# A change to a kernel

A Trainium2 kernel in raw Bass. Each change is traced through the code before it is run; then its result is given, and at the end why.

## The inputs

From the reference program:

~~~python
kernel_name = 'mk_macaron_d1_jaxref_r8_190ac3'
~~~

The reference program's inputs, by name, type and shape:

~~~text
L0_attn_queries: float32 [16, 256, 128]
L0_attn_keys: float32 [1, 512, 128]
L0_attn_values: float32 [1, 512, 128]
L0_attn_Wq_w: float32 [128, 128]
L0_attn_Wq_b: float32 [128]
L0_attn_Wk_w: float32 [128, 128]
L0_attn_Wk_b: float32 [128]
L0_attn_Wv_w: float32 [128, 128]
L0_attn_Wv_b: float32 [128]
L0_ffn_ln_scale: float32 [128]
L0_ffn_ln_bias: float32 [128]
L0_ffn_gate_w: float32 [8, 128]
L0_ffn_Wg: float32 [8, 128, 256]
L0_ffn_Wu: float32 [8, 128, 256]
L0_ffn_Wd: float32 [8, 256, 128]
L0_ffn_sWg: float32 [128, 256]
L0_ffn_sWu: float32 [128, 256]
L0_ffn_sWd: float32 [256, 128]
~~~

## The kernel

This version passes the check below. Parts that the changes do not touch are left out, as marked.

~~~python
from contextlib import ExitStack
import numpy as np
import concourse.bass as bass
from concourse import mybir
F32 = mybir.dt.float32
F32R = mybir.dt.float32r
BF16 = mybir.dt.bfloat16
U32 = mybir.dt.uint32
ALU = mybir.AluOpType
ACT = mybir.ActivationFunctionType
AX = mybir.AxisListType
P = 128
NB, S, H = 16, 256, 128
KEYS, NH, DH = 512, 16, 8
NE, INTER = 8, 256
LN_EPS, TOPK_EPS = 1e-5, 1e-5
GT = 4
GTOK = GT * P
NG = NB * S // GTOK
NTOK = NG * GTOK
WCOLS = 2 * INTER + 2 * H
KB = KEYS // P
HI, HJ = 4, 4
QROWS = 96
ROW, ROW_ID, ROW_W = 144, 128, 129
TILE = 256
BLK = TILE // P
NT = (2 * NTOK + NE * (TILE - 1)) // TILE
CAP = NTOK + TILE
SLOTS = NE * CAP + TILE
NOWHERE = 1 << 20
BG = 4
NBATCH = NG // BG
BT = BG * GT
RT = 27
TB = 15
STEPS = 2 * NG + NT
DOWNS = NG + NT
RING_KINDS = ("S", "PROJ", "YT", "MT")
IN_G, IN_C, IN_K = 4 * 16, 9 * 16, 9 * 16
POOL_SETS = 7
ZRING, YRING = 8, 4
NUM_MOVES, DEN_MOVES = 16 * 8, 16 * 4
LN_VAR = 7
def build(nc, d):
    with ExitStack() as ctx:
        def sb(name, shape, dt=F32):
            return ctx.enter_context(nc.sbuf_tensor(name, shape, dt))
        def sem(name):
            return ctx.enter_context(nc.semaphore(name))
        psum = ctx.enter_context(nc.psum_tensor("psum", [P, 8, 512], F32))
        x = sb("x", [P, NG, GTOK])
        ident = sb("ident", [P, P])
        w = sb("w", [P, NE + 1, WCOLS])
        w_now = sb("w_now", [P, 3, WCOLS])
        zrow = sb("zrow", [P, 2, NG * GT, ROW])
        row_ids = sb("row_ids", [P, 2, NG * GT], U32)
        padrow = sb("padrow", [P, BLK, ROW])
        zslot = sb("zslot", [P, 4, BLK, ROW])
        zslot_T = sb("zslot_T", [P, 2, TILE])
        work = sb("work", [P, 4, GTOK])
        silu, h = work[:, 0:2, :], work[:, 2:4, :]
        yrow = sb("yrow", [P, 4, BLK, H])
        ycomb = sb("ycomb", [P, 2, 2, GTOK])
        stats = sb("stats", [P, NBATCH, BT, 6])
        ln_tmp = sb("ln_tmp", [P, NBATCH, 4, BT])
        neg_mean = sb("neg_mean", [P, NBATCH, BT])
        var = sb("var", [P, NBATCH, BT])
        var_eps = sb("var_eps", [P, NBATCH, BT])
        rstd = sb("rstd", [P, NBATCH, BT])
        shift = sb("shift", [P, NBATCH, BT])
        var2 = sb("var2", [P, NBATCH, 3, BT])
        rstd2 = sb("rstd2", [P, NBATCH, BT])
        minus_half = sb("minus_half", [P, BT])
        eps = sb("eps", [P, BT])
        gate_t = sb("gate_t", [P, NE])
        ln_scale = sb("ln_scale", [P, 1])
        ln_bias = sb("ln_bias", [P, 1])
        gate_s = sb("gate_s", [P, 2, NE])
        gate_sum = sb("gate_sum", [P, 2, NE])
        ones = sb("ones", [P, P])
        ones_b = sb("ones_b", [P, P], BF16)
        before = sb("before", [P, P], BF16)
        rev = sb("rev", [P, NE])
        base = sb("base", [P, NE])
        lower = sb("lower", [1, NE, NE])
        by_tile = sb("by_tile", [1, 16])
        tile_no = sb("tile_no", [1, NT])
        r_a, r_b, r_c, r_d, r_p = (sb(f"r_{c}", [P, BT, NE]) for c in "abcdp")
        first_e, second_e = sb("first_e", [P, BT, NE]), sb("second_e", [P, BT, NE])
        r_1, r_2, r_e2, r_sum, r_3, r_4, r_5 = (sb(f"r_{n}", [P, BT]) for n in range(7))
        chosen = sb("chosen", [P, BT, NE], BF16)
        chosen_sum = sb("chosen_sum", [P, NBATCH, NE], BF16)
        slot_f = sb("slot_f", [P, 2, BT])
        slot = sb("slot", [P, NBATCH, 2, BT], U32)
        t_n, t_nt, t_end, t_pad = (sb(f"t_{n}", [1, NE]) for n in ("n", "nt", "end", "pad"))
        t_cmp = sb("t_cmp", [1, NE, 16])
        t_le = sb("t_le", [1, NE, NE])
        t_ge, t_gx = sb("t_ge", [1, NT, NE]), sb("t_gx", [1, NT, NE])
        t_et, t_st, t_dt, t_ec, t_row = (sb(f"t_{n}", [1, NT]) for n in ("et", "st", "dt", "ec", "row"))
        table = sb("table", [1, 3, NT], U32)
        k_stack = sb("k_stack", [P, HI, HJ, KEYS], F32R)
        v_pad = sb("v_pad", [P, KB, HI, HJ, 32])
        wq_hi = sb("wq_hi", [P, HI, QROWS], F32R)
        wq_lo = sb("wq_lo", [P, HI, QROWS], F32R)
        wk = sb("wk", [P, HI, QROWS])
        wvT = sb("wvT", [P, H])
        bq = sb("bq", [QROWS, HI])
        bk = sb("bk", [QROWS, HI])
        bv = sb("bv", [P, H])
        head_ind = sb("head_ind", [P, HJ])
        q_stack = sb("q_stack", [P, HI, GTOK], F32R)
        k_parts = q_stack
        yT = sb("yT", [P, 2, GTOK], F32R)
        yT_hi, yT_lo = yT[:, 0, :], yT[:, 1, :]
        neg_max = sb("neg_max", [P, 2, GT, HJ])
        max_stage = sb("max_stage", [P, GT, P], F32R)
        probs = sb("probs", [P, 2, HJ, GTOK])
        den_c = sb("den_c", [P, GTOK // DH])
        a_stats = sb("a_stats", [P, GT, 6])
        a_tmp = sb("a_tmp", [P, 5, GT])
        a_neg_mean, a_var_eps, a_rstd, a_shift = (sb(f"a_{n}", [P, GT]) for n in ("neg_mean", "var_eps", "rstd", "shift"))
        q_fp = work[0:32, 2:4, :]
        zT = probs[:].rearrange("p a j n -> p (a j) n")
        zslot_more = probs[:].rearrange("p a j n -> p (a j n)")[:, 0:4 * BLK * ROW].rearrange("p (r b c) -> p r b c", r=4, b=BLK)
        a_z = work[:, 0, :].rearrange("p (t f) -> p t f", t=GT)
        a_zT = work[:, 1, :]
        acc_a, acc_b, num, rden = (ycomb[:, n // 2, n % 2, :] for n in range(4))
        k_fp = ycomb[0:QROWS].rearrange("p a b n -> p (a b) n")
        keysT, valuesT = (yrow[:, 2 * n:2 * n + 2].rearrange("p a b n -> p (a b n)") for n in range(2))
        v_fp = zslot[:].rearrange("p a b c -> p (a b c)")[:, 0:512].rearrange("p (k c) -> p k c", k=KB)
        wq_raw = zslot[:].rearrange("p a b c -> p (a b c)")[:, 512:512 + HI * QROWS].rearrange("p (i c) -> p i c", i=HI)
        in_g, in_c, in_k, in_pad = sem("in_gates"), sem("in_consts"), sem("in_attention"), sem("in_pad")
        in_x = [sem(f"in_x{g}") for g in range(NG)]
        in_w = [sem(f"in_w{e}") for e in range(NE + 1)]
        gates_scaled, ones_set, pool_set = sem("gates_scaled"), sem("ones_set"), sem("pool_set")
        gates_summed, sums_read = sem("gates_summed"), sem("sums_read")
        k_projected, v_projected = sem("k_projected"), sem("v_projected")
        k_ready, k_split, k_stacked = sem("k_ready"), sem("k_split"), sem("k_stacked")
        wq_rounded, wq_split, v_ready, v_padded = sem("wq_rounded"), sem("wq_split"), sem("v_ready"), sem("v_padded")
        stat_done, var_step, rstd_done, shift_done = sem("stat_done"), sem("var_step"), sem("rstd_done"), sem("shift_done")
        var2_step, rstd2_done = sem("var2_step"), sem("rstd2_done")
        z_done, z_doubled, z_turned, zT_copied = sem("z_done"), sem("z_doubled"), sem("z_turned"), sem("zT_copied")
        logits_ready, rt_step, exp_done, pos_ready = sem("logits_ready"), sem("rt_step"), sem("exp_done"), sem("pos_ready")
        counted, tab_step = sem("counted"), sem("tab_step")
        ids_placed, dispatched, padded = sem("ids_placed"), sem("dispatched"), sem("padded")
        slot_in = [sem(f"slot_in{r}") for r in range(ZRING)]
        slot_out = [sem(f"slot_out{r}") for r in range(YRING)]
        slot_turned, slot_copied, w_copied = sem("slot_turned"), sem("slot_copied"), sem("w_copied")
        gate_ready, up_ready, silu_ready, h_ready = sem("gate_ready"), sem("up_ready"), sem("silu_ready"), sem("h_ready")
        down_done, shared_added, y_scaled = sem("down_done"), sem("shared_added"), sem("y_scaled")
        comb_in, comb_half, combined = [sem(f"comb_in{r}") for r in range(2)], sem("comb_half"), sem("combined")
        ln_stat, ln_var, ln_rstd, ln_shift, ln_done = sem("ln_stat"), sem("ln_var"), sem("ln_rstd"), sem("ln_shift"), sem("ln_done")
        s_filled, s_freed = sem("s_filled"), sem("s_freed")
        m_filled, m_freed = sem("m_filled"), sem("m_freed")
        q_rounded, q_ready = sem("q_rounded"), sem("q_ready")
        y_rounded, y_split, y_added = sem("y_rounded"), sem("y_split"), sem("y_added")
        max_hi, max_lo = sem("max_hi"), sem("max_lo")
        av_done, acc_copied = sem("av_done"), sem("acc_copied")
        num_placed, den_placed = sem("num_placed"), sem("den_placed")
        recip_stored, rden_placed = sem("recip_stored"), sem("rden_placed")
        recip_done, att_done, x_attended = sem("recip_done"), sem("att_done"), sem("x_attended")
        stored = sem("stored")
        Z_BANK, G_BANK, U_BANK, Y_BANK = (0, 1), (2, 3), (4, 5), (6, 7)
        L_BANK, POS_BANK, GS_BANK, N_BANK = (6, 7), (4, 5), 2, 3
        S_BANK, ACC_BANK, M_BANK = (0, 2), 4, (6, 7, 5)
        def bank(b, rows=P):
            return psum[0:rows, b, :]
        def of_group(buf, g):
            return buf[:, bass.ds(g, 1), :].rearrange("p a n -> p (a n)")
        def token_tile(buf, tau):
            return buf[:, tau // GT, (tau % GT) * P:(tau % GT + 1) * P]
        block = ctx.enter_context(nc.Block())
        def is_first(g):
            return isinstance(g, int) and g == 0
        AV_LAG = 2
        AT_RECIP, AT_POST = 3, 8
        PER_GROUP = HI * KB
        def att_events(k, end):
            dg, r = divmod(k, HI * KB)
            i, kb = divmod(r, KB)
            u = HI * dg + i
            ahead = u + (2 if kb == KB - 1 else 1)
            m = [] if ahead >= HI * end else [("M", ahead, (kb + 1) % GT, j) for j in range(HJ)]
            out = m[:2]
            if dg + 1 < end:
                norm = {0: ("LNS", 0), 1: ("LNS", 1), 2: ("LNS", 2), 3: ("LNS", 3), 5: ("LNN", 0), 6: ("LNN", 1), 7: ("YT", 0), 8: ("YT", 1)}
                out += [(name, dg + 1, part) for name, part in [norm[r]]] if r in norm else []
            if kb == (1 if i == HI - 2 else 0) and u + 2 < HI * end:
                out += [("PROJ", u + 2)]
            out += [("AV", k - AV_LAG)]
            if kb == KB - 1 and u + 1 < HI * end:
                out += [("MT", u + 1)]
            if r % (2 * KB) == AV_LAG - 1:
                out += [("EVAC", 2 * dg + i // 2 - 1)]
            out += m[2:3] + [("SA", u, kb, 0)] + [("S", u, kb, 0)] + m[3:] + [("SA", u, kb, 1)] + [("S", u, kb, 1)]
            if r == AT_RECIP:
                out += [("RECIP", dg - 1)]
            if r == AT_POST:
                out += [("POST", dg - 1)]
            return out
        def number(events, start):
            out = []
            for ev in events:
                out.append((*ev, start) if ev[0] in RING_KINDS or ev[0] == "SA" else ev)
                start += ev[0] in RING_KINDS
            return out
        first_maxima = [("M", u, qt, j) for u in range(2) for qt in range(GT) for j in range(HJ)][:20]
        opening = [("LNS", 0, part) for part in range(4)] + [("LNN", 0, 0), ("LNN", 0, 1), ("YT", 0, 0), ("YT", 0, 1)]
        opening += [("PROJ", 0), ("PROJ", 1)] + first_maxima[:18] + [("MT", 0)] + first_maxima[18:]
        opening += [e for k in range(PER_GROUP) for e in att_events(k, NG)
                    if not (e[0] in ("AV", "EVAC", "RECIP", "POST") and e[1] < 0)]
        RING0 = sum(e[0] in RING_KINDS for e in opening)
        opening = number(opening, -RING0)
        middle = number([e for k in range(PER_GROUP, 2 * PER_GROUP) for e in att_events(k, NG)], 0)
        RING = sum(e[0] in RING_KINDS for e in middle)
        final = [e for k in range(PER_GROUP, 2 * PER_GROUP) for e in att_events(k, 2)]
        final = number(final + [("AV", 2 * PER_GROUP - n) for n in range(AV_LAG, 0, -1)] + [("EVAC", 3), ("RECIP", 1), ("POST", 1)], 0)
        RING_END = sum(e[0] in RING_KINDS for e in final)
        assert RING % 2 == 0
        def ring_uses(events):
            mt, sc = {}, {}
            for ev in opening + (events if events is not opening else []):
                if ev[0] == "MT":
                    mt[ev[1]] = ev[-1]
                if ev[0] == "S" and ev[3] == 1:
                    sc[ev[1] * KB + ev[2]] = ev[-1]
            return mt, sc
        def ring_bank(use):
            return S_BANK[(RING0 + use) % 2]
        def m_bank(r):
            def of(r):
                return M_BANK[1 if r % 64 == 63 else r % 64 % 3]
            return of(r), next((q for q in range(r - 1, -1, -1) if of(q) == of(r)), None)
        def att_windows(window):
            window[0](0, opening)
            with window[1].Fori(0, NG - 2) as g:
                window[0](g, middle)
            window[0](NG - 2, final)
        def downs_before(k):
            return k // 2 if k < 2 * NG else NG + max(0, k - 2 * NG - 1)
        def uses(ring, ph, n):
            return ph * len(range(n % ring, NT, ring)) + n // ring
        def slots_of(n):
            r = n % ZRING
            return zslot[:, r] if r < 4 else zslot_more[:, r - 4]
        @block.sync
        def _(sp):
            def load_x(g):
                sp.dma_start(x[:, g, :].rearrange("p (b n) -> p b n", b=2),
                             d["x"][2 * g:2 * g + 2].rearrange("b (p t) f -> p b (t f)", t=2)).then_inc(in_x[g], 16)
            def load(to, of, done):
                sp.dma_start(to, d[of]).then_inc(done, 16)
            def load_expert(e):
                wg, wu, wd = (d["sWg"], d["sWu"], d["sWd"]) if e == 0 else (d["Wg"][e - 1], d["Wu"][e - 1], d["Wd"][e - 1])
                sp.dma_start(w[:, e, 0:INTER], wg).then_inc(in_w[e], 16)
                sp.dma_start(w[:, e, INTER:2 * INTER], wu).then_inc(in_w[e], 16)
                sp.dma_start(w[:, e, 2 * INTER:].rearrange("p (i n) -> p i n", i=2),
                             wd.rearrange("(i p) n -> p i n", i=2)).then_inc(in_w[e], 16)
            for g in range(2):
                load_x(g)
            load(ident[:], "c_ident", in_g)
            for to, of in ((gate_t[:], "gate_t"), (ln_scale[:], "ln_scale"), (ln_bias[:], "ln_bias")):
                load(to, of, in_g)
            for g in range(2, NG):
                load_x(g)
            for to, of in ((rev[:], "c_rev"), (base[:], "c_base"), (lower[:].rearrange("p e f -> p (e f)"), "c_lower"),
                           (by_tile[:], "c_by_tile"), (tile_no[:], "c_tile_no"), (ones_b[:], "c_ones"), (before[:], "c_before"),
                           (padrow[:].rearrange("p b c -> p (b c)"), "c_pad"),
                           (row_ids[:].rearrange("p k t -> p (k t)"), "c_ids")):
                load(to, of, in_c)
            for to, of in ((wk[:].rearrange("p i c -> p (i c)"), "wk"), (keysT, "keysT"), (wvT[:], "wvT"), (valuesT, "valuesT"),
                           (wq_raw.rearrange("p i c -> p (i c)"), "wq"), (bq[:], "bq"), (bk[:], "bk"), (bv[:], "bv"),
                           (head_ind[:], "c_head")):
                load(to, of, in_k)
            load_expert(0)
            sp.wait_ge(in_c, IN_C)
            sp.dma_start(d["zd"][NE * CAP:].rearrange("(b p) c -> p b c", b=BLK), padrow[:]).then_inc(in_pad, 16)
            for e in range(1, NE + 1):
                load_expert(e)
            def ffn(ph):
                sp.wait_ge(tab_step, (ph + 1) * TB)
                for e in range(NE):
                    at = sp.value_load(table[0:1, 2, e:e + 1], min_val=0, max_val=NE * CAP - TILE)
                    sp.dma_start(d["zd"][bass.ds(at, TILE)].rearrange("(b p) c -> p b c", b=BLK), padrow[:]).then_inc(padded, 16)
                sp.wait_ge(padded, (ph + 1) * NE * 16)
                sp.wait_ge(in_pad, 16)
                sp.wait_ge(dispatched, (ph + 1) * 2 * NG * GT * 16)
                if ph == 0:
                    sp.wait_ge(v_padded, HI)
                    sp.wait_ge(wq_split, 1)
                for n in range(NT):
                    at = sp.value_load(table[0:1, 0, n:n + 1], min_val=0, max_val=NE * CAP)
                    if n >= ZRING:
                        sp.wait_ge(slot_out[n % YRING], (uses(YRING, ph, n - ZRING) + 1) * BLK * 16)
                    elif n % ZRING >= 4:
                        sp.wait_ge(up_ready, ph * STEPS + 2 * NG)
                    sp.dma_start(slots_of(n), d["zd"][bass.ds(at, TILE)].rearrange("(b p) c -> p b c", b=BLK)).then_inc(slot_in[n % ZRING], 16)
                for r in range(YRING):
                    sp.wait_ge(slot_out[r], uses(YRING, ph + 1, r) * BLK * 16)
                for g in range(NG):
                    if g >= 2:
                        sp.wait_ge(combined, ph * NG + g - 1)
                    for k in range(2):
                        sp.dma_start(ycomb[:, g % 2, k, :],
                                     d["yd"][(k * NG + g) * GTOK:(k * NG + g + 1) * GTOK].rearrange("(p t) f -> p (t f)", t=GT)
                                     ).then_inc(comb_in[g % 2], 16)
            half = 2 * DH
            def place(g):
                if not is_first(g):
                    sp.wait_ge(x_attended, g)
                for n, of in ((0, acc_a), (1, acc_b)):
                    sp.wait_ge(acc_copied, 2 * g + (n + 1))
                    for i in range(2):
                        to = (2 * n + i) * HJ * DH
                        sp.dma_start(den_c[to:to + HJ * DH, :],
                                     of[half + DH * i:P:2 * half, :]).then_inc(den_placed, 16)
                    for j in range(HJ):
                        sp.dma_start(num[32 * j + n * half:32 * j + (n + 1) * half, :],
                                     of[32 * j:32 * j + half, :]).then_inc(num_placed, 16)
                sp.wait_ge(recip_done, g + 1)
                sp.dma_start(d["recip"].rearrange("i j (e f) -> (i j e) f", e=DH), den_c[:]).then_inc(recip_stored, 16)
                sp.wait_ge(recip_stored, g * 16 + 16)
                for j in range(HJ):
                    sp.dma_start(rden[32 * j:32 * j + 32, :],
                                 d["recip"][:, j, :].unsqueeze(1).broadcast_to([HI, DH, GTOK])).then_inc(rden_placed, 16)
            ffn(0)
            place(0)
            with sp.Fori(1, NG) as g:
                place(g)
            sp.wait_ge(x_attended, NG)
            ffn(1)
            for g in range(NG):
                sp.wait_ge(combined, NG + g + 1)
                for b in range(2):
                    sp.dma_start(d["out"][2 * g + b].rearrange("(p t) f -> p (t f)", t=2),
                                 x[:, g, b * S:(b + 1) * S]).then_inc(stored, 16)
            sp.wait_ge(stored, 16 * NB)
        @block.tensor
        def _(pe):
            mm = nc.tensor.matmul
            def turn(out, in_):
                return nc.tensor.transpose(out, in_, ident[:])
            def three(out, wh, wl, mh, ml, start, stop):
                mm(out, wh, mh, start=start, stop=False)
                mm(out, wh, ml, start=False, stop=False)
                return mm(out, wl, mh, start=False, stop=stop)
            pe.wait_ge(in_g, IN_G)
            pe.wait_ge(ones_set, 1)
            pe.wait_ge(gates_scaled, 2)
            mm(psum[:, GS_BANK, 0:2 * NE], ones[:], gate_s[:].rearrange("p a e -> p (a e)"),
               start=True, stop=True).then_inc(gates_summed, 1)
            def prepare(ph):
                def turn_z(b):
                    for g in range(BG * b, BG * b + BG):
                        pe.wait_ge(z_done, ph * NG + g + 1)
                        if g >= 2:
                            pe.wait_ge(zT_copied, ph * NG + g - 1)
                        for t in range(GT):
                            last = turn(psum[:, Z_BANK[g % 2], t * P:(t + 1) * P], zrow[:, 0, g * GT + t, 0:H])
                        last.then_inc(z_turned, 1)
                def logits(b):
                    pe.wait_ge(zT_copied, ph * NG + BG * (b + 1))
                    for t in range(BT):
                        last = mm(psum[:, L_BANK[b], t * NE:(t + 1) * NE],
                                  zT[:, BG * b + t // GT, (t % GT) * P:(t % GT + 1) * P], gate_s[:, 0, :], start=True, stop=True)
                    last.then_inc(logits_ready, 1)
                def positions(b):
                    n = ph * NBATCH + b
                    pe.wait_ge(rt_step, n * RT + 15)
                    out = psum[:, POS_BANK[b], 0:BT * NE]
                    mm(out, before[:], chosen[:].rearrange("p t e -> p (t e)"), start=True, stop=False)
                    for t in range(b):
                        mm(out.rearrange("p (t e) -> p t e", e=NE), ones_b[:],
                           chosen_sum[:, t, :].unsqueeze(1).broadcast_to([P, BT, NE]), start=False, stop=False)
                    for t in range(BT - 1):
                        last = mm(out[:, (t + 1) * NE:].rearrange("p (t e) -> p t e", e=NE), ones_b[:],
                                  chosen[:, t, :].unsqueeze(1).broadcast_to([P, BT - 1 - t, NE]), start=False, stop=t == BT - 2)
                    last.then_inc(pos_ready, 1)
                def count():
                    for b in range(NBATCH):
                        last = mm(psum[:, N_BANK, 0:NE], ones_b[:], chosen_sum[:, b, :], start=b == 0, stop=b == NBATCH - 1)
                    last.then_inc(counted, 1)
# ... lines 384 to 394 left out
            def project_keys():
                pe.wait_ge(in_k, IN_K)
                for i in range(HI):
                    if i > 0:
                        pe.wait_ge(k_ready, 2 * i)
                    mm(bank(G_BANK[0], QROWS), wk[:, i, :], keysT, start=True, stop=True).then_inc(k_projected, 1)
                pe.wait_ge(k_ready, 2 * HI)
                for kb in range(KB):
                    last = mm(psum[:, G_BANK[0], kb * H:(kb + 1) * H], valuesT[:, kb * P:(kb + 1) * P], wvT[:],
                              start=True, stop=True)
                last.then_inc(v_projected, 1)
# ... lines 406 to 436 left out
                def down_shared(g):
                    pe.wait_ge(h_ready, s0 + 2 * g + 2)
                    if g >= 2:
                        pe.wait_ge(shared_added, ph * NG + g - 1)
                    for t in range(GT):
                        for i in range(2):
                            last = mm(psum[:, Y_BANK[g % 2], t * H:(t + 1) * H], h[:, i, t * P:(t + 1) * P],
                                      w[:, 0, 2 * INTER + i * H:2 * INTER + (i + 1) * H], start=i == 0, stop=i == 1)
                    last.then_inc(down_done, 1)
                def turn_slots(n):
                    pe.wait_ge(slot_in[n % ZRING], (uses(ZRING, ph, n) + 1) * 16)
                    if n >= 2:
                        pe.wait_ge(slot_copied, ph * NT + n - 1)
                    for b in range(BLK):
                        last = turn(psum[:, Z_BANK[n % 2], b * P:(b + 1) * P], slots_of(n)[:, b, 0:H])
                    last.then_inc(slot_turned, 1)
# ... lines 453 to 480 left out
            def attend(g0, events):
                mt_use, s_use = ring_uses(events)
                def claim(use):
                    if use >= 2 - RING0:
                        pe.wait_ge(s_freed, g0 * RING + (RING0 + use - 1))
                    return ring_bank(use)
                for ev in events:
# ... lines 488 to 499 left out
                    elif kind == "M":
# ... lines 501 to 505 left out
                        b, prior = m_bank(r)
                        if prior is not None:
                            pe.wait_ge(m_freed, g0 * 64 + (prior + 1))
                        mm(bank(b), q_stack[0:QROWS, i, qt * P:(qt + 1) * P], k_stack[0:QROWS, i, j, :],
# ... lines 510 to 555 left out
        def _(act):
            def prepare(ph):
                def copy_zT(b):
                    for g in range(BG * b, BG * b + BG):
                        act.wait_ge(z_turned, ph * NG + g + 1)
                        nc.scalar.copy(zT[:, g, :], bank(Z_BANK[g % 2])).then_inc(zT_copied, 1)
                def double_z(b):
                    act.wait_ge(z_done, ph * NG + BG * (b + 1))
                    nc.scalar.copy(zrow[:, 1, BT * b:BT * (b + 1), 0:H], zrow[:, 0, BT * b:BT * (b + 1), 0:H]).then_inc(z_doubled, 1)
                def exps(b):
                    n = ph * NBATCH + b
                    act.wait_ge(rt_step, n * RT + 4)
                    nc.scalar.activation(r_p[:], r_d[:], ACT.Exp).then_inc(exp_done, 1)
                    act.wait_ge(rt_step, n * RT + 9)
                    nc.scalar.activation(r_e2[:], r_2[:], ACT.Exp).then_inc(exp_done, 1)
# ... lines 571 to 576 left out
            def keys_and_values():
                act.wait_ge(in_k, IN_K)
                act.wait_ge(k_split, 1)
                for i in range(HI):
                    act.wait_ge(k_projected, i + 1)
                    nc.scalar.activation(k_fp[:, i, :], bank(G_BANK[0], QROWS), ACT.Relu, bias=bk[:, i:i + 1]).then_inc(k_ready, 1)
                    nc.scalar.activation(k_parts[0:QROWS, i, :], bank(G_BANK[0], QROWS), ACT.Relu, bias=bk[:, i:i + 1]).then_inc(k_ready, 1)
            def stack_keys():
                act.wait_ge(v_ready, 1)
                act.wait_ge(pool_set, POOL_SETS)
                v_heads = v_fp.rearrange("p k (j i c) -> p k i j c", i=HI, j=HJ)
                for i in range(HI):
                    c = DH * (i % 2)
                    nc.scalar.activation(v_pad[:, :, i, :, c:c + DH], v_heads[:, :, i, :, :], ACT.Relu).then_inc(v_padded, 1)
                act.wait_ge(k_split, HI + 1)
                for i in range(HI):
                    for j in range(HJ):
                        nc.scalar.activation(k_stack[:, i, j, :], k_parts[:, i, :].bitcast(F32), ACT.Copy,
                                             scale=head_ind[:, j:j + 1]).then_inc(k_stacked, 1)
            def ffn(ph):
                s0, d0 = ph * STEPS, ph * DOWNS
                def gate(k):
                    act.wait_ge(gate_ready, s0 + k + 1)
                    if k >= 2:
                        act.wait_ge(h_ready, s0 + k - 1)
                    nc.scalar.activation(silu[:, k % 2, :], bank(G_BANK[k % 2]), ACT.Silu).then_inc(silu_ready, 1)
                def copy_slots(n):
                    act.wait_ge(slot_turned, ph * NT + n + 1)
                    if n >= 2:
                        act.wait_ge(up_ready, s0 + 2 * NG + n - 1)
                    nc.scalar.copy(zslot_T[:, n % 2, :], psum[:, Z_BANK[n % 2], 0:TILE]).then_inc(slot_copied, 1)
                def scale_y(n):
                    act.wait_ge(down_done, d0 + NG + n + 1)
                    if n >= 4 or ph:
                        act.wait_ge(slot_out[n % YRING], uses(YRING, ph, n) * BLK * 16)
                    for b in range(BLK):
                        last = nc.scalar.activation(yrow[:, n % YRING, b, :], psum[:, Y_BANK[n % 2], b * H:(b + 1) * H], ACT.Copy,
                                                    scale=slots_of(n)[:, b, ROW_W:ROW_W + 1])
                    last.then_inc(y_scaled, 1)
# ... lines 616 to 626 left out
            def normalise(g, half):
                for t in (2 * half, 2 * half + 1):
                    last = nc.scalar.activation(a_z[:, t, :], of_group(x, g)[:, t * H:(t + 1) * H], ACT.Identity,
                                                bias=a_shift[:, t:t + 1], scale=a_rstd[:, t:t + 1])
                if half == 1:
                    last.then_inc(ln_done, 1)
# ... lines 633 to 688 left out
        def _(dve):
# ... lines 690 to 692 left out
            def spread(v, n):
                return v.unsqueeze(2).broadcast_to([*v.shape, n])
            nc.vector.memset(ones[:], 1.0).then_inc(ones_set, 1)
            def prepare(ph):
                def moments(b):
                    for t in range(BT):
                        g = BG * b + t // GT
                        if t % GT == 0:
                            if ph == 0:
                                dve.wait_ge(in_x[g], 16)
                            else:
                                dve.wait_ge(x_attended, g + 1)
                        nc.vector.bn_stats(stats[:, b, t, :], token_tile(x, BT * b + t)).then_inc(stat_done, 1)
                def variance(b):
# ... lines 707 to 713 left out
                    dve.wait_ge(var_step, n * LN_VAR + 3)
                    ts(neg_mean[:, b, :], total, -0.5, None, ALU.mult).then_inc(var_step, 1)
                    stt(out=apart2, in0=apart, scalar=0.25, in1=apart, op0=ALU.mult, op1=ALU.mult).then_inc(var_step, 1)
                    dve.wait_ge(var_step, n * LN_VAR + 5)
                    stt(out=var[:, b, :], in0=m2, scalar=1.0 / H, in1=apart2, op0=ALU.mult, op1=ALU.add).then_inc(var_step, 1)
                    dve.wait_ge(var_step, n * LN_VAR + 6)
                    ts(var_eps[:, b, :], var[:, b, :], LN_EPS, None, ALU.add).then_inc(var_step, 1)
                def normalise(b):
                    n = ph * NBATCH + b
                    for g in range(BG * b, BG * b + BG):
                        dve.wait_ge(shift_done, n * BG + g % BG + 1)
                        for t in range(GT):
                            c = (g % BG) * GT + t
                            last = ts(zrow[:, 0, g * GT + t, 0:H], token_tile(x, g * GT + t), rstd[:, b, c:c + 1], shift[:, b, c:c + 1],
                                      ALU.mult, ALU.add)
                        last.then_inc(z_done, 1)
                def route(b, part):
# ... lines 731 to 733 left out
                    def done(ins):
                        ins.then_inc(rt_step, 1)
                    def after(step):
                        dve.wait_ge(rt_step, n * RT + step)
# ... lines 738 to 770 left out
                    else:
# ... lines 772 to 775 left out
                        after(17)
                        done(ts(r_4[:], r_3[:], 1.0, None, ALU.add))
                        after(18)
                        done(nc.vector.reciprocal(r_5[:], r_4[:]))
                        after(19)
                        done(ts(zrow[:, 0, tiles, ROW_W], r_5[:], 0.5, None, ALU.mult))
                        after(20)
                        done(tt(zrow[:, 1, tiles, ROW_W], zrow[:, 0, tiles, ROW_W], r_e2[:], ALU.mult))
                        dve.wait_ge(pos_ready, n + 1)
                        done(tt(r_a[:], psum[:, POS_BANK[b], 0:BT * NE].rearrange("p (t e) -> p t e", e=NE),
# ... lines 786 to 795 left out
                def tabulate():
                    def done(ins):
                        ins.then_inc(tab_step, 1)
                    def after(step):
                        dve.wait_ge(tab_step, ph * TB + step)
# ... lines 801 to 819 left out
                    done(tt(t_dt[:], tile_no[:], t_st[:], ALU.subtract))
                    done(ts(t_ec[:], t_et[:], float(CAP), None, ALU.mult))
                    after(11)
                    done(stt(out=t_row[:], in0=t_dt[:], scalar=float(TILE), in1=t_ec[:], op0=ALU.mult, op1=ALU.add))
                    after(12)
                    done(ts(table[:, 0, :], t_row[:], float(NE * CAP), None, ALU.min))
                    done(ts(table[:, 1, :], t_et[:], float(NE - 1), 1.0, ALU.min, ALU.add))
                    done(tt(table[:, 2, 0:NE], t_n[:], base[0:1, :], ALU.add))
                moments(0)
                variance(0)
                if ph == 0:
                    dve.wait_ge(in_g, IN_G)
                    ts(gate_s[:, 0, :], gate_t[:], ln_scale[:], None, ALU.mult).then_inc(gates_scaled, 1)
                    ts(gate_s[:, 1, :], gate_t[:], ln_bias[:], None, ALU.mult).then_inc(gates_scaled, 1)
                    dve.wait_ge(gates_summed, 1)
                    cp(gate_sum[:].rearrange("p a e -> p (a e)"), psum[:, GS_BANK, 0:2 * NE]).then_inc(sums_read, 1)
# ... lines 836 to 847 left out
            def split_keys():
                for i in range(HI):
                    dve.wait_ge(k_ready, 2 * i + 2)
                    tt(k_parts[32:64, i, :], k_fp[32:64, i, :], k_parts[32:64, i, :].bitcast(F32), ALU.subtract).then_inc(k_split, 1)
                dve.wait_ge(in_k, IN_K)
                dve.wait_ge(v_projected, 1)
                tt(v_fp, bank(G_BANK[0]).rearrange("p (k c) -> p k c", k=KB), bv[:].unsqueeze(1).broadcast_to([P, KB, H]),
                   ALU.add).then_inc(v_ready, 1)
                cp(wq_hi[:], wq_raw).then_inc(wq_rounded, 1)
                dve.wait_ge(wq_rounded, 1)
                tt(wq_lo[:], wq_raw, wq_hi[:].bitcast(F32), ALU.subtract).then_inc(wq_split, 1)
            def ffn(ph):
                s0, d0 = ph * STEPS, ph * DOWNS
                def product(k):
                    dve.wait_ge(up_ready, s0 + k + 1)
                    dve.wait_ge(silu_ready, s0 + k + 1)
                    if downs_before(k):
                        dve.wait_ge(down_done, d0 + downs_before(k))
                    tt(h[:, k % 2, :], silu[:, k % 2, :], bank(U_BANK[k % 2]), ALU.mult).then_inc(h_ready, 1)
                def add_shared(g):
                    dve.wait_ge(down_done, d0 + g + 1)
                    stt(out=x[:, g, :], in0=bank(Y_BANK[g % 2]), scalar=0.5, in1=x[:, g, :], op0=ALU.mult, op1=ALU.add).then_inc(shared_added, 1)
                def copy_weights(n):
                    if ph == 0:
                        for e in range(1, NE + 1) if n == 0 else ():
                            dve.wait_ge(in_w[e], 48)
                    e = dve.value_load(table[0:1, 1, n:n + 1], min_val=1, max_val=NE)
                    if n >= 3:
                        dve.wait_ge(down_done, d0 + NG + n - 2)
                    cp(w_now[:, n % 3, :].unsqueeze(1), w[:, bass.ds(e, 1), :]).then_inc(w_copied, 1)
# ... lines 878 to 897 left out
            def a_moments(rows, tiles):
                for t in tiles:
                    nc.vector.bn_stats(a_stats[:, t, :], rows[:, t * H:(t + 1) * H]).then_inc(ln_stat, 1)
            def a_variance(n, part):
                mean_e, mean_o, m2_e, m2_o = (a_stats[:, :, c] for c in (1, 4, 2, 5))
                total, apart, apart2, m2, v = (a_tmp[:, c, :] for c in range(5))
                if part == 0:
                    dve.wait_ge(ln_stat, n * GT + GT)
                    tt(total, mean_e, mean_o, ALU.add).then_inc(ln_var, 1)
                    tt(apart, mean_e, mean_o, ALU.subtract).then_inc(ln_var, 1)
                    tt(m2, m2_e, m2_o, ALU.add).then_inc(ln_var, 1)
                    dve.wait_ge(ln_var, n * LN_VAR + 3)
                    ts(a_neg_mean[:], total, -0.5, None, ALU.mult).then_inc(ln_var, 1)
                    stt(out=apart2, in0=apart, scalar=0.25, in1=apart, op0=ALU.mult, op1=ALU.mult).then_inc(ln_var, 1)
                    ts(v, m2, 1.0 / H, LN_EPS, ALU.mult, ALU.add).then_inc(ln_var, 1)
                else:
                    dve.wait_ge(ln_var, n * LN_VAR + 6)
                    tt(a_var_eps[:], v, apart2, ALU.add).then_inc(ln_var, 1)
            def reciprocals(g):
                dve.wait_ge(den_placed, g * DEN_MOVES + DEN_MOVES)
                nc.vector.reciprocal(den_c[:], den_c[:]).then_inc(recip_done, 1)
            def attend(g0, events):
                mt_use, _ = ring_uses(events)
                for ev in events:
                    kind = ev[0]
                    if kind == "M":
                        _, u, qt, j = ev
                        r = 16 * u + 4 * qt + j
                        dve.wait_ge(m_filled, g0 * 64 + (r + 1))
                        b, _ = m_bank(r)
                        reduce(neg_max[:, u % 2, qt, j:j + 1], bank(b), AX.X, ALU.max, negate=True).then_inc(m_freed, 1)
                        if qt == GT - 1 and j == HJ - 1:
                            dve.wait_ge(m_freed, g0 * 64 + 16 * (u + 1))
                            if u >= 1:
                                dve.wait_ge(s_filled, g0 * RING + (RING0 + mt_use[u - 1] + 1))
                            cp(max_stage[:, :, QROWS:QROWS + HJ], neg_max[:, u % 2]).then_inc(max_hi, 1)
                            dve.wait_ge(max_hi, g0 * HI + (u + 1))
                            tt(max_stage[:, :, QROWS + HJ:QROWS + 2 * HJ], neg_max[:, u % 2],
                               max_stage[:, :, QROWS:QROWS + HJ].bitcast(F32), ALU.subtract).then_inc(max_lo, 1)
                    elif kind == "LNS":
                        _, dg, part = ev
                        if part < 2:
                            a_moments(of_group(x, g0 + dg), (2 * part, 2 * part + 1))
                        else:
                            a_variance(g0 + dg, part - 2)
                    elif kind == "RECIP":
                        reciprocals(g0 + ev[1])
            prepare(0)
            split_keys()
            ffn(0)
            dve.wait_ge(combined, NG)
            dve.wait_ge(pool_set, POOL_SETS)
            att_windows((attend, dve))
            prepare(1)
            ffn(1)
        @block.gpsimd
        def _(pool):
            nc.gpsimd.memset(minus_half[:], -0.5).then_inc(pool_set, 1)
            nc.gpsimd.memset(eps[:], LN_EPS).then_inc(pool_set, 1)
            nc.gpsimd.memset(zrow[:, :, :, ROW_W + 1:], 0.0).then_inc(pool_set, 1)
            pool.wait_ge(pool_set, 3)
            def set_up():
                nc.gpsimd.memset(max_stage[:].bitcast(F32), 0.0).then_inc(pool_set, 1)
                nc.gpsimd.memset(v_pad[:], 0.0).then_inc(pool_set, 1)
                pool.wait_ge(pool_set, 5)
                for i in range(2):
                    c = 2 * DH + DH * i
                    nc.gpsimd.memset(v_pad[:, :, i:HI:2, :, c:c + DH], 1.0).then_inc(pool_set, 1)
                pool.wait_ge(pool_set, POOL_SETS)
                nc.gpsimd.memset(k_parts[:].bitcast(F32), 1.0).then_inc(k_split, 1)
            def prepare(ph):
                def deviations(b):
                    n = ph * NBATCH + b
                    pool.wait_ge(var_step, (n + 1) * LN_VAR)
                    for c in range(0, BT, GT):
                        nc.gpsimd.tensor_tensor(rstd[:, b, c:c + GT], var_eps[:, b, c:c + GT], minus_half[:, 0:GT], ALU.pow).then_inc(rstd_done, 1)
                        pool.wait_ge(rstd_done, n * BG + c // GT + 1)
                        nc.gpsimd.tensor_tensor(shift[:, b, c:c + GT], neg_mean[:, b, c:c + GT], rstd[:, b, c:c + GT], ALU.mult).then_inc(shift_done, 1)
                def deviations2(b):
                    n = ph * NBATCH + b
                    scaled, squared, with_eps = (var2[:, b, c, :] for c in range(3))
                    nc.gpsimd.tensor_tensor(scaled, var[:, b, :], rstd[:, b, :], ALU.mult).then_inc(var2_step, 1)
                    pool.wait_ge(var2_step, n * 3 + 1)
                    nc.gpsimd.tensor_tensor(squared, scaled, rstd[:, b, :], ALU.mult).then_inc(var2_step, 1)
                    pool.wait_ge(var2_step, n * 3 + 2)
                    nc.gpsimd.tensor_tensor(with_eps, squared, eps[:], ALU.add).then_inc(var2_step, 1)
                    pool.wait_ge(var2_step, n * 3 + 3)
                    nc.gpsimd.tensor_tensor(rstd2[:, b, :], with_eps, minus_half[:], ALU.pow).then_inc(rstd2_done, 1)
                def dispatch(b):
                    n = ph * NBATCH + b
                    pool.wait_ge(rt_step, (n + 1) * RT)
                    pool.wait_ge(z_doubled, n + 1)
                    for t in range(BT):
                        for k in range(2):
                            nc.gpsimd.indirect_dma_start(d["zd"], bass.IndirectOffsetOnAxis(ap=slot[:, b, k, t:t + 1], axis=0),
                                                         zrow[:, k, BT * b + t, :], None).then_inc(dispatched, 16)
                deviations(0)
                deviations2(0)
                deviations(1)
                deviations2(1)
                if ph == 0:
                    set_up()
                    pool.wait_ge(in_c, IN_C)
                    nc.gpsimd.tensor_copy(zrow[:, :, :, ROW_ID].bitcast(U32), row_ids[:]).then_inc(ids_placed, 1)
                    pool.wait_ge(ids_placed, 1)
                dispatch(0)
                dispatch(1)
            def ffn(ph):
                for n in range(NT):
                    pool.wait_ge(y_scaled, ph * NT + n + 1)
                    for b in range(BLK):
                        nc.gpsimd.indirect_dma_start(d["yd"], bass.IndirectOffsetOnAxis(ap=slots_of(n)[:, b, ROW_ID:ROW_ID + 1].bitcast(U32), axis=0),
                                                     yrow[:, n % YRING, b, :], None, bounds_check=2 * NTOK - 1,
                                                     oob_is_err=False).then_inc(slot_out[n % YRING], 16)
            def deviation(n):
                pool.wait_ge(ln_var, n * LN_VAR + LN_VAR)
                nc.gpsimd.tensor_tensor(a_rstd[:], a_var_eps[:], minus_half[:, 0:GT], ALU.pow).then_inc(ln_rstd, 1)
                pool.wait_ge(ln_rstd, n + 1)
                nc.gpsimd.tensor_tensor(a_shift[:], a_neg_mean[:], a_rstd[:], ALU.mult).then_inc(ln_shift, 1)
            def attend(g0, events):
                for ev in events:
                    kind, use = ev[0], ev[-1]
                    if kind == "POST":
                        post(g0 + ev[1])
                    elif kind == "LNS" and ev[2] == 3:
                        deviation(g0 + ev[1])
                    elif kind == "PROJ":
                        u = ev[1]
                        i = u % HI
                        pool.wait_ge(s_freed, g0 * RING + (RING0 + use + 1))
                        pool.wait_ge(q_rounded, g0 * HI + (u + 1))
                        nc.gpsimd.tensor_tensor(q_stack[0:32, i, :], q_fp[:, u % 2, :],
                                                q_stack[0:32, i, :].bitcast(F32), ALU.subtract).then_inc(q_ready, 1)
                    elif kind == "YT":
                        g, half = g0 + ev[1], ev[2]
                        cols = slice(2 * half * P, 2 * (half + 1) * P)
                        pool.wait_ge(s_freed, g0 * RING + (RING0 + use + 1))
                        pool.wait_ge(y_rounded, 2 * g + (half + 1))
                        nc.gpsimd.tensor_tensor(yT_lo[:, cols], a_zT[:, cols], yT_hi[:, cols].bitcast(F32),
                                                ALU.subtract).then_inc(y_split, 1)
                        if half == 1:
                            nc.gpsimd.tensor_tensor(of_group(x, g), of_group(x, g), a_z.rearrange("p t f -> p (t f)"),
                                                    ALU.add).then_inc(y_added, 1)
            def post(g):
                pool.wait_ge(rden_placed, g * (16 * HJ) + 16 * HJ)
                pool.wait_ge(num_placed, g * NUM_MOVES + NUM_MOVES)
                nc.gpsimd.tensor_tensor(num, num, rden, ALU.mult).then_inc(att_done, 1)
                pool.wait_ge(att_done, g + 1)
                pool.wait_ge(y_added, g + 1)
                for t in range(2):
                    xs = of_group(x, g).rearrange("p (b k t) -> p b k t", b=2, t=2)[:, :, :, t]
                    last = nc.gpsimd.tensor_tensor(xs, xs, num.rearrange("p (b t k) -> p b t k", b=2, t=2)[:, :, t, :], ALU.add)
                last.then_inc(x_attended, 1)
            prepare(0)
            ffn(0)
            pool.wait_ge(combined, NG)
            att_windows((attend, pool))
            prepare(1)
            ffn(1)
def kernel(L0_attn_queries, L0_attn_keys, L0_attn_values, L0_attn_Wq_w, L0_attn_Wq_b, L0_attn_Wk_w, L0_attn_Wk_b,
           L0_attn_Wv_w, L0_attn_Wv_b, L0_ffn_ln_scale, L0_ffn_ln_bias, L0_ffn_gate_w, L0_ffn_Wg, L0_ffn_Wu, L0_ffn_Wd,
           L0_ffn_sWg, L0_ffn_sWu, L0_ffn_sWd):
    import concourse.bacc as bacc
    from concourse.bass_utils import run_bass_kernel_spmd
    f32 = np.float32
    def arr(a):
        return np.ascontiguousarray(np.asarray(a))
    def stack_weights(w):
        w = arr(w).T.reshape(H, HJ, HI, DH).transpose(0, 2, 1, 3).reshape(H, HI, 1, HJ * DH)
        return np.ascontiguousarray(np.repeat(w, 3, axis=2).reshape(H, HI * QROWS))
    def stack_bias(b):
        b = arr(b).reshape(HJ, HI, DH).transpose(0, 2, 1).reshape(HJ * DH, HI)
        return np.ascontiguousarray(np.tile(b, (3, 1)))
    def bits(a):
        return np.ascontiguousarray(a.astype(np.int32)).view(f32)
    def row(a):
        return np.ascontiguousarray(np.asarray(a, f32).reshape(1, -1))
    def half_width(a):
        return np.ascontiguousarray(a.astype(mybir.dt.np(BF16)))
    p = np.arange(P)
    copies = p[:, None] < QROWS
    head = np.where(copies, (p[:, None] % 32) // DH == np.arange(HJ), (p[:, None] - QROWS) % HJ == np.arange(HJ))
    head = head & (p[:, None] < QROWS + 2 * HJ)
    tau = np.arange(NG * GT)
    ids = (tau[None, :] // GT) * GTOK + p[:, None] * GT + tau[None, :] % GT
    pad = np.zeros((P, BLK, ROW), f32)
    pad[:, :, ROW_ID] = bits(np.full((P, BLK), NOWHERE))
    arrays = {
# ... lines 1086 to 1088 left out
        "bv": np.ascontiguousarray(np.tile(arr(L0_attn_Wv_b)[None, :], (P, 1))),
# ... lines 1090 to 1093 left out
        "c_rev": np.ascontiguousarray(np.tile(row(NE - np.arange(NE)), (P, 1))),
        "c_base": np.ascontiguousarray(np.tile(row(CAP * np.arange(NE)), (P, 1))),
        "c_lower": row(np.arange(NE)[None, :] <= np.arange(NE)[:, None]),
        "c_by_tile": row(TILE * np.arange(16)), "c_tile_no": row(np.arange(NT)),
        "c_ones": half_width(np.ones((P, P))), "c_before": half_width(p[:, None] < p[None, :]),
        "c_pad": np.ascontiguousarray(pad.reshape(P, BLK * ROW)),
        "c_ids": np.ascontiguousarray(np.concatenate([ids, ids + NTOK], axis=1).astype(np.uint32)),
    }
    nc = bacc.Bacc("TRN2", target_bir_lowering=False, num_devices=1)
    d = {n: nc.dram_tensor(f"in_{n}", a.shape, mybir.dt.from_np(a.dtype), kind="ExternalInput").ap() for n, a in arrays.items()}
    d["out"] = nc.dram_tensor("out_x", (NB, S, H), F32, kind="ExternalOutput").ap()
    d["recip"] = nc.dram_tensor("recip", (HI, HJ, GTOK), F32).ap()
    d["zd"] = nc.dram_tensor("slot_rows", (SLOTS, ROW), F32).ap()
    d["yd"] = nc.dram_tensor("result_rows", (2 * NTOK, H), F32).ap()
# ... lines 1108 to 1111 left out
~~~

## The check

Each version is built for the chip and then run in the instruction-level simulator with its race detector on. The run must end, and the outputs must be finite and agree with the reference within bounds. A version can fail by a data race, a semaphore race, a deadlock, NaN or inf, wrong values, a read of memory that it has not written, or a refusal by the build. The simulator fills memory that was never written with NaN and refuses most reads of bytes that still belong to an earlier tile.

## Change 1, to the kernel above

~~~diff
--- before.py
+++ after.py
@@ -40,6 +40,7 @@
 IN_G, IN_C, IN_K = 4 * 16, 9 * 16, 9 * 16
 POOL_SETS = 7
 ZRING, YRING = 8, 4
+AHEAD = 4
 NUM_MOVES, DEN_MOVES = 16 * 8, 16 * 4
 LN_VAR = 7
 def build(nc, d):
@@ -989,6 +990,9 @@
                     pool.wait_ge(z_doubled, n + 1)
                     for t in range(BT):
                         for k in range(2):
+                            m = 2 * (BT * n + t) + k
+                            if m >= AHEAD:
+                                pool.wait_ge(dispatched, (m + 1 - AHEAD) * 16)
                             nc.gpsimd.indirect_dma_start(d["zd"], bass.IndirectOffsetOnAxis(ap=slot[:, b, k, t:t + 1], axis=0),
                                                          zrow[:, k, BT * b + t, :], None).then_inc(dispatched, 16)
                 deviations(0)
~~~

### Trace

1. The diff, hunk by hunk.
   - Hunk 1 adds the constant `AHEAD = 4`. No buffer, bank or shape changes.
   - Hunk 2, inside `dispatch(b)` on the gpsimd queue, adds the index `m = 2 * (BT * n + t) + k` and `pool.wait_ge(dispatched, (m + 1 - AHEAD) * 16)` before each indirect DMA once `m >= AHEAD`. It touches the semaphore `dispatched`; the scatters from `zrow` to `d["zd"]` through `slot` are unchanged.

2. The constants and the name `m`.
   - `GTOK` = 512, `NG` = 4096 / 512 = 8, `BG` = 4, `NBATCH` = 2, `BT` = 16.
   - `n = ph * NBATCH + b` takes 0, 1, 2, 3, so `m` runs 0..31, 32..63, 64..95, 96..127.
   - Each `m` is exactly the number of scatters already issued by pool, because the t loop encloses the k loop and each body issues one DMA. No other `m` or `AHEAD` conflicts with these names in the printed lines.

3. Can the new wait ask for more than will ever arrive?
   - At m = 4 the wait is for 16, with scatters 0..3 issued (64 in total when complete).
   - At m = 40 it is for 592, with 640 issued.
   - At m = 127 it is for 1984, with 2032 issued.
   - The target is always 48 below the issued total, so earlier DMAs alone can meet it. None of those DMAs depends on a later pool instruction.
   - The sync side still waits for `(ph + 1) * 2 * NG * GT * 16`, which is 1024 and then 2048, and 64 and 128 scatters supply exactly those. Deadlock closes here.

4. Does the wait delay something that pool owes another engine before `dispatch` ends? In `prepare`, `dispatch(0)` and `dispatch(1)` follow all of `deviations`, `deviations2` and `set_up`. The next pool work, `ffn(ph)`, needs `y_scaled`, which itself lies behind the full `dispatched` wait. The delay only consumes time. Part of `prepare` on the other engines is left out, but it cannot change pool's own order.

5. Which increments can meet the new wait? The first trips:
   - m = 0..3: four scatters are issued with no wait among them, each `.then_inc(dispatched, 16)`.
   - m = 4: pool waits for 16. The intended meaning is that scatter 0 has landed.
   - Scatters 0, 1, 2 and 3 are all in flight on the same semaphore. Value 16 is met by scatter 2 complete with scatter 0 unfinished, or by a mix of single engine increments from several scatters.
   - DMA Bandwidth & Descriptors, a page of the Trainium skill, says that the 16 engines finish independently and that two DMAs in flight sharing one semaphore let a threshold pass before the earlier one has landed. It asks for one semaphore per slot in flight.

6. Could the single issuing queue rescue this? All scatters come from gpsimd, in issue order. The same page of the Trainium skill states that nothing orders DMAs across the engines, and that a later descriptor's completion does not guarantee an earlier one's write. Queue position therefore does not establish which scatter meets the count.

7. A middle trip and the phase boundary.
   - At m = 5 the wait is for 32. The only proven fact is a count of at least 16, so scatters 1..4 may all be outstanding in part and any pair can supply it.
   - At m = 40 the wait is for 592 while up to 48 further units may be pending, so the ambiguity persists.
   - At m = 64 the wait for 976 lies behind phase 0, where sync has seen 1024 and the later chain through `combined` has passed. That one is already met. Waits for 992 and 1008 at m = 65 and 66, and 1024 at m = 67, are met too.
   - From m = 68, target 1040, the ambiguity returns with scatters 64..67 in flight.

8. Do the printed waits of the prior kernel have the same form? Sync waits for `dispatched` only at the complete 1024 or 2048. `padded` is taken at `(ph + 1) * NE * 16`, again the whole sum. `slot_out[r]` is separate per ring position, and `scale_y` waits for all earlier uses before pool can issue the next pair. These thresholds need every increment issued so far, so they name one set. The new wait is a partial sum over DMAs in flight, a different form.

9. Is any data damaged? The new wait guards no reuse: `zrow` and `slot` are not rewritten between scatters here, and ffn reads `d["zd"]` behind the full count. Values should stay right, and no memory race is added. The fault is confined to the semaphore.

10. Weighing. No deadlock, illegal operand or data hazard comes from the printed change. What remains is `pool.wait_ge(dispatched, 16)` at m = 4, which four unordered DMAs can satisfy in different ways, on every schedule. The forecast is that the race detector reports a semaphore race on `dispatched` in phase 0's first batch; the residual doubt is whether it treats one gpsimd queue as ordered.

Verdict before the run: it fails with a semaphore race (chance of passing: 10 in 100).

### Result

The version failed with a semaphore race.

~~~text
SemaphoreRace: Pool (I-9562) waits for semaphore $152 dispatched >= 16, which can be met by Pool (I-9550) (incremented it to 16) and also by Pool (I-9559) (incremented it to 64): on hardware the wait may pass after either.
~~~

## Trying a fix

Step 5 found it: Pool's I-9562 is the wait for 16 at m = 4, and I-9550 (to 16) and I-9559 (to 64) are likely scatters 0 and 3. A repair needs one semaphore per window position, which keeps the sliding window of four; Sync's total must be split likewise.

~~~diff
--- before.py
+++ after.py
@@ -145,5 +145,6 @@
         logits_ready, rt_step, exp_done, pos_ready = sem("logits_ready"), sem("rt_step"), sem("exp_done"), sem("pos_ready")
         counted, tab_step = sem("counted"), sem("tab_step")
-        ids_placed, dispatched, padded = sem("ids_placed"), sem("dispatched"), sem("padded")
+        ids_placed, padded = sem("ids_placed"), sem("padded")
+        dispatched = [sem(f"dispatched{r}") for r in range(AHEAD)]
         slot_in = [sem(f"slot_in{r}") for r in range(ZRING)]
         slot_out = [sem(f"slot_out{r}") for r in range(YRING)]
@@ -287,5 +288,6 @@
                 sp.wait_ge(padded, (ph + 1) * NE * 16)
                 sp.wait_ge(in_pad, 16)
-                sp.wait_ge(dispatched, (ph + 1) * 2 * NG * GT * 16)
+                for r in range(AHEAD):
+                    sp.wait_ge(dispatched[r], (ph + 1) * (2 * NG * GT // AHEAD) * 16)
                 if ph == 0:
                     sp.wait_ge(v_padded, HI)
@@ -993,7 +995,7 @@
                             m = 2 * (BT * n + t) + k
                             if m >= AHEAD:
-                                pool.wait_ge(dispatched, (m + 1 - AHEAD) * 16)
+                                pool.wait_ge(dispatched[m % AHEAD], m // AHEAD * 16)
                             nc.gpsimd.indirect_dma_start(d["zd"], bass.IndirectOffsetOnAxis(ap=slot[:, b, k, t:t + 1], axis=0),
-                                                         zrow[:, k, BT * b + t, :], None).then_inc(dispatched, 16)
+                                                         zrow[:, k, BT * b + t, :], None).then_inc(dispatched[m % AHEAD], 16)
                 deviations(0)
                 deviations2(0)
~~~

Before scatter m, its semaphore has exactly m // 4 issued increments and the wait asks for all of them, so no other scatter can meet it. Each semaphore takes 16 scatters a phase, so Sync's 256 and 512 are complete totals. Three more semaphores are needed; a left-out line that uses dispatched as a single semaphore would break the build, which is unlikely because the printed full wait guards the only reader. Chance of passing: 91 in 100.

The patched version passed the check.

The pass confirms that the race is gone and that the build accepts the list; the patched version was not run on a chip. The patch cures the fault: four scatters may still be out. It gives up release by any finished scatter, since scatter m waits for m - 4. "A repair needs one semaphore per window position" is too strong: a full wait for `m * 16` at every fourth m would do. The forecast guessed at left-out lines.

## Why change 1 failed

A count shared by several DMAs in flight names the DMAs that a wait means only when every increment that the wait does not count is ordered after the wait, or after the increments that it counts. A wait, on the engine that issues the DMAs, for every increment issued so far meets this. That several DMAs in flight can fill one shared count comes from the message and from the DMA page of the Trainium skill. Before the change, sync's waits for the full 1024 and 2048 protected these lines.

By the printed code, a chip would not lose data through the failing wait. It only throttles issue; `d["zd"]` is read after sync's full totals, which every increment must supply. The ambiguity is real on hardware but nothing relies on which scatter landed (not run).

The trace in hindsight. Step 5 decided it, and the result settles step 10's doubt: for this wait, one gpsimd queue does not count as ordering the scatters' increments.

Step 7 names too few scatters at m = 5: scatter 0 may be outstanding too, so the range is 0..4, with 80 units issued and only 16 proven.

Step 8 is false in "These thresholds need every increment issued so far". At n = 8 sync waits for 32 on `slot_out[0]`, while the pair of n = 4 may already be issued. What protects it is `scale_y(4)`, which first waits for the same 32, so the later increments are ordered after those that sync counts.

Step 9 rightly found no data at risk from the wait. The patched version leaves the scatters and their operands as they were and changes only which semaphore each one counts on and the waits for those counts.

To carry over. When a wait is added to a stream of DMAs sharing one semaphore, look for the increments that it does not count. If one of them is ordered neither after the wait nor after the counted increments, the count names no particular DMA. One semaphore per slot in flight, waited for its full earlier total before the next use is issued, leaves no such increment.
